# A change to a kernel

A Trainium2 kernel in Tile. Each change is traced through the code before it is run; then its result is given, and at the end why.

## The inputs

From the reference program:

~~~python
kernel_name = 'mk_recurrent_d1_jaxref_r4_9e49bf'
~~~

The reference program's inputs, by name, type and shape:

~~~text
L0_attn_hidden_states: float32 [4, 512, 512]
L0_attn_slope_rate: float32 [16, 1, 1]
L0_attn_w_qkv: float32 [6144, 512]
L0_attn_w_gate: float32 [2048, 512]
L0_attn_w_out: float32 [512, 2048]
L0_attn_norm_w: float32 [2048]
L0_ffn_router_weight: float32 [64, 512]
L0_ffn_router_bias: float32 [64]
L0_ffn_expert_bias: float32 [64, 512]
~~~

## The kernel

This version passes the check below. Parts that the changes do not touch are left out, as marked.

~~~python
from contextlib import ExitStack
import concourse.bass as bass
import concourse.tile as tile
from concourse import mybir
from concourse._compat import with_exitstack
from concourse.masks import make_identity
F32 = mybir.dt.float32
F32R = mybir.dt.float32r
AF = mybir.ActivationFunctionType
ALU = mybir.AluOpType
AX = mybir.AxisListType
P = 128
NH = 16
GH = 2
NG = NH // GH
PB = 2
# ... lines 17 to 19 left out
WARM = 24
PASSES = ((0, 0), (0, 1), (1, 0))
PRODUCTS = (
# ... lines 23 to 44 left out
):
    nc = tc.nc
    T, F = x.shape
    FC = F // P
    E = expert_b.shape[0]
    N = 512
    B = T // N
    NT = N // P
    KC = FC // 2
    VH = NH // 4
    VW = VH * P
    PSUM = bass.MemoryType.PSUM
# ... lines 57 to 64 stand in the diff
    ps_mm = pool(ctx, "ps_mm", 4, space=PSUM)
    ps_sc = pool(ctx, "ps_sc", 3, space=PSUM)
    ps_o = pool(ctx, "ps_o", 1, space=PSUM)
    def tok(b, t):
        return bass.ds(b * N + t * P, P)
    def split_hi(hi, src):
        nc.scalar.copy(hi, src)
    def split_lo(eng, lo, src, hi):
        eng.tensor_tensor(lo, src, hi.bitcast(F32), ALU.subtract)
    slopes = const.tile([P, NH], F32, tag="slopes", name="slopes")
    rb = const.tile([P, E], F32, tag="rb", name="rb")
    rw = const.tile([P, FC, E], F32, tag="rw", name="rw")
    nw = const.tile([P, NH], F32, tag="nw", name="nw")
    ident = const.tile([P, P], F32, tag="ident", name="ident")
# ... lines 79 to 92 stand in the diff
        for b in range(B) for h in range(NH)
    }
    def make_first():
        nc.gpsimd.memset(mhalf, -0.5)
        make_identity(nc, ident)
        nc.gpsimd.memset(ones, 1.0)
    def warm_up(n):
        ps = ps_o.tile([P, P], F32, tag="o", name="warm")
        for _ in range(n):
            nc.tensor.transpose(ps, ident, ident)
    def make_dist():
        nc.gpsimd.iota(
            dist[:, 0, :], pattern=[[-1, P]], base=0, channel_multiplier=1,
            allow_small_or_imprecise_dtypes=True,
        )
        nc.gpsimd.iota(
            dist[:, 1, :], pattern=[[-1, P]], base=-1, channel_multiplier=0,
# ... lines 110 to 123 stand in the diff
                d[:, 0, :], d[:, 0, :], pattern=[[1, P]],
# ... lines 125 to 145 stand in the diff
            dst, src, stats[b][:, t, 0:1], rstd[b][:, t : t + 1], ALU.subtract, ALU.mult
        )
    def rsqrt(dst, var, scale, eps, name):
        n = dst.shape[1]
        v = small.tile([P, NT], F32, tag="var", name=f"v_{name}")
        nc.vector.tensor_scalar(v[:, 0:n], var, scale, eps, ALU.mult, ALU.add)
        nc.gpsimd.tensor_tensor(dst, v[:, 0:n], mhalf[:, 0:n], ALU.pow)
    xts = {}
    def load_x(stage, b, t):
        xt = stage.tile([P, F], F32, tag="x", name=f"x_{b}_{t}")
        nc.sync.dma_start(out=xt, in_=x[tok(b, t), :])
        xts[b, t] = xt
    def layer_norm(b, t):
        xt = xts[b, t]
# ... lines 160 to 163 left out
        normalise(xt, xt, b, t)
    xfs = {}
    def transpose(stage, p, j, t):
        b = p * PB + j
        if j == 0:
            xfs[p, t] = stage.tile([P, PB, FC, P], F32, tag="xf", name=f"xf_{p}_{t}", bufs=2)
        pt = ps_sc.tile([P, FC, P], F32, tag="sc", name=f"pt_{b}_{t}")
# ... lines 171 to 198 stand in the diff
                ps, xfs[p, t][:, j, c, :], rw[:, c, :], start=(c == 0), stop=(c == FC - 1)
            )
        nc.vector.tensor_tensor(scores[b][:, t, :], ps, rb, ALU.add)
    def route(b):
        sc = scores[b]
        top = small.tile([P, NT], F32, tag="top", name=f"top_{b}")
        nc.vector.reduce_max(top, sc, axis=AX.X)
        nc.vector.tensor_tensor(sc, sc, top[:, :, None].to_broadcast([P, NT, E]), ALU.subtract)
        nc.scalar.activation(sc, sc, AF.Exp)
        den = small.tile([P, NT], F32, tag="den", name=f"den_{b}")
# ... lines 209 to 258 stand in the diff
            wa = wp.tile([P, 2, 2, w], F32R, tag="wa", name=f"wa_{n}")
            wb = wp.tile([P, 2, w], F32R, tag="wb", name=f"wb_{n}")
            ws = wp.tile([P, 2, 4, w], F32R, tag="ws", name=f"ws_{n}")
            self.of = {"A11": wa[:, :, 0], "A12": wa[:, :, 1], "A22": wb}
            self.of |= {f"S{i + 1}": ws[:, :, i] for i in range(4)}
            def part(w, src, eng):
                def do():
                    split_hi(w[:, 0], src)
                    split_lo(eng, w[:, 1], src, w[:, 0])
# ... lines 268 to 275 left out
    def unit(name, operands, c11, rest, after):
# ... lines 277 to 281 left out
        def add(dst, bank, what):
            nc.vector.tensor_tensor(dst, bank, what, ALU.add)
        for i, (wn, xn, k, first) in enumerate(PRODUCTS):
            if i < 3:
                banks[k] = ps_mm.tile([P, N], F32, tag="mm", name=f"u{k}_{name}")
            ps = banks[k]
            for c in range(KC):
                for n, (wi, xi) in enumerate(PASSES):
                    lhsT, rhs = operands(wn, xn, wi, xi, c)
                    nc.tensor.matmul(
                        ps, lhsT, rhs, start=(first and c == 0 and n == 0),
                        stop=(c == KC - 1 and n == len(PASSES) - 1),
                        skip_group_check=not first,
                    )
            if i == 0:
                nc.scalar.copy(temp("s1"), ps)
            elif i == 1:
                add(temp("a"), ps, s["s1"])
            elif i == 2:
                add(temp("e"), ps, s["a"])
            elif i == 3:
                c11(ps)
            else:
                dst, then = rest[i - 4]
                add(dst, ps, s["e" if i == 4 else "a"])
# ... lines 307 to 312 stand in the diff
        sg = wk.tile([P, N], F32, tag="sg", name=f"sg_{name}")
        nc.scalar.activation(sg, src, AF.Sigmoid)
        nc.vector.tensor_tensor(dst, src, sg, ALU.mult)
    def v_weights(p, g, rawp, sump, wp):
        def loads(raw):
            r = raw.rearrange("p i k (c w) -> p i (k c) w", c=KC)
            per = VH // GH
            return [
                (r[:, i, :, bass.ts(j, GH * P)], w_v[(2 * g + i) * per + j])
# ... lines 322 to 337 stand in the diff
        )
    qs, ks, gts, vin, dec, at, kd, qd, st = ({} for _ in range(9))
    def head_weights(p, name, a, b, pools):
        def loads(raw):
            return [
                (raw[:, i].rearrange("p k w -> p (k w)"), w_head[hd, kind])
# ... lines 344 to 382 stand in the diff
    def chunks(a):
        return a.rearrange("p (c m) -> p c m", m=P)
    def scores_qk(b, h, attp):
        s, d = (b, h), dec[b // PB, h]
        q, k = chunks(qs[s]), chunks(ks[s])
        pa = ps_sc.tile([P, NT, P], F32, tag="sc", name=f"sa_{b}_{h}")
        for c in range(NT):
            nc.tensor.matmul(pa[:, c], k[:, c], q[:, c], start=True, stop=True)
        pk = ps_sc.tile([P, NT - 1, P], F32, tag="sc", name=f"kt_{b}_{h}")
        for c in range(NT - 1):
            nc.tensor.transpose(pk[:, c], k[:, c], ident)
        at[s] = attp.tile([P, NT, P], F32, tag="at", name=f"at_{b}_{h}")
        nc.vector.tensor_tensor(
            at[s], pa, d[:, 0, None, :].to_broadcast([P, NT, P]), ALU.mult
        )
        kd[s] = attp.tile([P, NT - 1, P], F32, tag="kd", name=f"kd_{b}_{h}")
        nc.scalar.activation(kd[s], pk, AF.Copy, scale=kdecay[:, h : h + 1])
        qd[s] = attp.tile([P, NT - 1, P], F32, tag="qd", name=f"qd_{b}_{h}")
        nc.gpsimd.tensor_tensor(
# ... lines 402 to 408 stand in the diff
        for c in range(NT - 1):
            nc.tensor.matmul(ps[:, c], kd[s][:, c], v_of(b, h, c), start=True, stop=True)
        r = attp.tile([P, NT - 1, P], F32, tag="st", name=f"st_{b}_{h}")
        nc.scalar.copy(r[:, 0], ps[:, 0])
        for c in range(1, NT - 1):
            nc.vector.scalar_tensor_tensor(
# ... lines 415 to 423 stand in the diff
            if c > 0:
                nc.tensor.matmul(o, st[s][:, c - 1], qd[s][:, c - 1], start=False, stop=True)
        y = attp.tile([P, N], F32, tag="y", name=f"y_{b}_{h}")
# ... lines 427 to 445 stand in the diff
            nc.tensor.matmul(
# ... lines 447 to 511 stand in the diff
                layer_norm(p * PB + j, t)
# ... lines 513 to 658 stand in the diff
    import concourse.tile as _tile
    from concourse import mybir as _mybir
    from concourse.bass_utils import run_bass_kernel_spmd as _run
    a = {k.split("_", 2)[2]: _np.asarray(v) for k, v in inputs.items()}
    x = a["hidden_states"]
    F = x.shape[-1]
    FC = F // P
    wr = a["w_qkv"].reshape(NH, 3, P, FC, P)
# ... lines 667 to 669 left out
    w_o = a["w_out"].reshape(F, NG, GH, P).transpose(1, 3, 2, 0)
# ... lines 671 to 683 left out
    args = [
        nc.dram_tensor(k, v.shape, _mybir.dt.from_np(v.dtype), kind="ExternalInput").ap()
        for k, v in arrays.items()
    ]
    T = arrays["in_x_dram"].shape[0]
    args.append(nc.dram_tensor("out_dram", (T, F), F32, kind="ExternalOutput").ap())
# ... lines 690 to 694 left out
~~~

## The check

Each version is built for the chip and then run in the instruction-level simulator with its race detector on. The run must end, and the outputs must be finite and agree with the reference within bounds. A version can fail by a data race, a semaphore race, a deadlock, NaN or inf, wrong values, a read of memory that it has not written, or a refusal by the build. The simulator fills memory that was never written with NaN and refuses most reads of bytes that still belong to an earlier tile. Tile gives a tile its slot at its first write; tiles of one tag take their slots in the order in which the code first writes them, while other ready work may be reordered; a deadlock over slots is found when the kernel is built.

## Change 1, to the kernel above

~~~diff
--- before.py
+++ after.py
@@ -57,8 +57,11 @@
     DRAM = bass.MemoryType.DRAM
     def pool(stack, name, bufs=1, **kw):
         return stack.enter_context(tc.tile_pool(name=name, bufs=bufs, **kw))
+    def left(stack, name, bufs=1):
+        return pool(stack, name, bufs, side="left", reuse_waits="tile")
+    def right(stack, name, bufs=1):
+        return pool(stack, name, bufs, side="right", reuse_waits="tile")
     const = pool(ctx, "const")
-    xb = pool(ctx, "xb")
     wk = pool(ctx, "wk", 2)
     small = pool(ctx, "small", 4)
     dram = pool(ctx, "dram", space=DRAM)
@@ -79,14 +82,18 @@
     ones = const.tile([P, 1], F32, tag="ones", name="ones")
     mhalf = const.tile([P, NT], F32, tag="mhalf", name="mhalf")
     dist = const.tile([P, 2, P], F32, tag="dist", name="dist")
-    left = const.tile([P, 1], F32, tag="left", name="left")
+    rest_of = const.tile([P, 1], F32, tag="rest_of", name="rest_of")
     kdecay = const.tile([P, NH], F32, tag="kdecay", name="kdecay")
     bdecay = const.tile([P, NH], F32, tag="bdecay", name="bdecay")
-    ebs = const.tile([P, 2, F], F32R, tag="ebs", name="ebs")
     decay_d = [dram.tile([P, 2, P], F32, tag=f"decay{h}", name=f"decay_{h}") for h in range(NH)]
     v_d = {
         (b, g): dram.tile([NT, P, VW], F32, tag=f"v{b}_{g}", name=f"v_{b}_{g}")
         for b in range(B) for g in range(NH // VH)
+    }
+    xf_d = [dram.tile([P, PB, FC, P], F32, tag=f"xf{t}", name=f"xf_{t}") for t in range(NT)]
+    wT_d = [dram.tile([P, NT, P], F32, tag=f"wT{b}", name=f"wTd_{b}") for b in range(B)]
+    blocks_d = {
+        n: dram.tile([P, 2, KC, N], F32, tag=f"b{n}", name=f"bd_{n}") for _, n, _, _ in PRODUCTS
     }
     y_d = {
         (b, h): dram.tile([P, N], F32, tag=f"y{b}_{h}", name=f"y_{b}_{h}")
@@ -110,14 +117,15 @@
             allow_small_or_imprecise_dtypes=True,
         )
         nc.gpsimd.iota(
-            left, pattern=[[0, 1]], base=1 - P, channel_multiplier=1,
+            rest_of, pattern=[[0, 1]], base=1 - P, channel_multiplier=1,
             allow_small_or_imprecise_dtypes=True,
         )
         nc.gpsimd.tensor_scalar(dist[:, 0, :], dist[:, 0, :], 0.0, None, ALU.min)
-    def make_decays(stage):
-        nc.scalar.activation(kdecay, slopes, AF.Exp, scale=left[:, 0:1])
-        nc.scalar.activation(bdecay, slopes, AF.Exp, scale=-float(P))
-        for h in range(NH):
+    def make_decays(stage, hs):
+        if hs[0] == 0:
+            nc.scalar.activation(kdecay, slopes, AF.Exp, scale=rest_of[:, 0:1])
+            nc.scalar.activation(bdecay, slopes, AF.Exp, scale=-float(P))
+        for h in hs:
             d = stage.tile([P, 2, P], F32, tag="mkdecay", name=f"mkdecay_{h}", bufs=2)
             nc.scalar.activation(d, dist, AF.Exp, scale=slopes[:, h : h + 1])
             nc.gpsimd.affine_select(
@@ -125,21 +133,21 @@
                 compare_op=ALU.is_ge, fill=0.0, base=0, channel_multiplier=-1,
             )
             nc.sync.dma_start(out=decay_d[h], in_=d)
-    def load_eb(stage):
-        raw = stage.tile([P, F], F32, tag="x", name="raw_eb")
-        nc.sync.dma_start(out=raw[0:E, :], in_=expert_b)
-        nc.sync.dma_start(out=raw[E : 2 * E, :], in_=expert_b)
-        split_hi(ebs[:, 0, :], raw)
-        split_lo(nc.gpsimd, ebs[:, 1, :], raw, ebs[:, 0, :])
     stats = [const.tile([P, NT, 2], F32, tag=f"stats{b}", name=f"stats{b}") for b in range(B)]
     rstd = [const.tile([P, NT], F32, tag=f"rstd{b}", name=f"rstd{b}") for b in range(B)]
     rms = [const.tile([P, NT], F32, tag=f"rms{b}", name=f"rms{b}") for b in range(B)]
     sumw = [const.tile([P, NT], F32, tag=f"sumw{b}", name=f"sumw{b}") for b in range(B)]
-    BN = ("B11", "B21", "B22")
-    TN = ("T1", "T2", "T3", "T4")
-    bsum = xb.tile([P, len(BN), 2, KC, N], F32R, tag="bsum", name="bsum")
-    tsum = xb.tile([P, len(TN), 2, KC, N], F32R, tag="tsum", name="tsum")
-    blocks = {n: bsum[:, i] for i, n in enumerate(BN)} | {n: tsum[:, i] for i, n in enumerate(TN)}
+    xb_stack = ExitStack()
+    XN = [n for _, n, _, _ in PRODUCTS]
+    NX = 3
+    xa = pool(ctx, "xa")
+    xb = left(xb_stack, "xb")
+    blocks = {}
+    def block(p, i, xpool, slot):
+        n = XN[i]
+        blocks[p, n] = xpool.tile([P, 2, KC, N], F32R, tag=f"x{slot}", name=f"blk_{n}_{p}")
+    def load_block(p, i):
+        nc.sync.dma_start(out=blocks[p, XN[i]].bitcast(F32), in_=blocks_d[XN[i]])
     scores, wT, sq = {}, {}, {}
     def normalise(dst, src, b, t):
         nc.vector.tensor_scalar(
@@ -171,28 +179,42 @@
         for c in range(FC):
             nc.tensor.transpose(pt[:, c, :], xts[b, t][:, bass.ts(c, P)], ident)
         nc.scalar.copy(xfs[p, t][:, j], pt)
-    def combine(stage, p, t):
-        xf = xfs[p, t]
-        b11, b12, b21, b22 = xf[:, 0, 0:KC], xf[:, 1, 0:KC], xf[:, 0, KC:], xf[:, 1, KC:]
-        s = stage.tile([P, len(TN), KC, P], F32, tag="ts", name=f"ts_{p}_{t}", bufs=1)
-        sub = lambda d, a, b: nc.vector.tensor_tensor(d, a, b, ALU.subtract)
+    def halves(xf):
+        return xf[:, 0, 0:KC], xf[:, 1, 0:KC], xf[:, 0, KC:], xf[:, 1, KC:]
+    def split_blocks(p, t, eng, srcs):
+        for n, src in srcs:
+            blk = blocks[p, n][:, :, :, bass.ts(t, P)]
+            split_hi(blk[:, 0], src)
+            split_lo(eng, blk[:, 1], src, blk[:, 0])
+    def combine(stage, p, t, eng):
+        b11, b12, b21, b22 = halves(xfs[p, t])
+        s = stage.tile([P, 4, KC, P], F32, tag="ts", name=f"ts_{p}_{t}_{len(xfs)}", bufs=1)
+        sub = lambda d, a, b: eng.tensor_tensor(d, a, b, ALU.subtract)
         sub(s[:, 0], b12, b11)
         sub(s[:, 1], b22, s[:, 0])
         sub(s[:, 2], b22, b12)
         sub(s[:, 3], b21, s[:, 1])
-        bt, tt = bsum[:, :, :, :, bass.ts(t, P)], tsum[:, :, :, :, bass.ts(t, P)]
-        first = xf[:, 0].rearrange("p (k c) m -> p k c m", c=KC)
-        for hi, lo, src in (
-            (bt[:, 0:2, 0], bt[:, 0:2, 1], first),
-            (tt[:, :, 0], tt[:, :, 1], s),
-            (bt[:, 2, 0], bt[:, 2, 1], b22),
-        ):
-            split_hi(hi, src)
-            split_lo(nc.vector, lo, src, hi)
-    def logits(p, j, t):
+        split_blocks(p, t, eng, (
+            ("B11", b11), ("T2", s[:, 1]), ("T1", s[:, 0]), ("B21", b21), ("T3", s[:, 2]),
+            ("B22", b22), ("T4", s[:, 3]),
+        ))
+    def plain(p, t, eng):
+        b11, b12, b21, b22 = halves(xfs[p, t])
+        split_blocks(p, t, eng, (("B11", b11), ("T1", b12), ("B21", b21), ("B22", b22)))
+    def save_xf(t):
+        nc.sync.dma_start(out=xf_d[t], in_=xfs[0, t])
+    def load_xf(stage, t):
+        xfs[0, t] = stage.tile([P, PB, FC, P], F32, tag="xf", name=f"xf_again_{t}", bufs=2)
+        nc.sync.dma_start(out=xfs[0, t], in_=xf_d[t])
+    def save_blocks(t):
+        for n in XN:
+            nc.sync.dma_start(
+                out=blocks_d[n][:, :, :, bass.ts(t, P)], in_=blocks[1, n][:, :, :, bass.ts(t, P)].bitcast(F32),
+            )
+    def logits(stage, p, j, t):
         b = p * PB + j
         if t == 0:
-            scores[b] = wk.tile([P, NT, E], F32, tag="scores", name=f"scores_{b}")
+            scores[b] = stage.tile([P, NT, E], F32, tag="scores", name=f"scores_{b}")
         ps = ps_sc.tile([P, E], F32, tag="sc", name=f"lg_{b}_{t}")
         for c in range(FC):
             nc.tensor.matmul(
@@ -209,50 +231,61 @@
         nc.vector.reduce_sum(den, sc, axis=AX.X)
         nc.vector.reciprocal(den, den)
         nc.vector.tensor_tensor(sc, sc, den[:, :, None].to_broadcast([P, NT, E]), ALU.mult)
-    def route_best(b):
+    def route_best(stage, b):
         sc = scores[b]
         best = small.tile([P, NT, TOP_K], F32, tag="best", name=f"best_{b}")
-        rest = wk.tile([P, NT, E], F32, tag="sg", name=f"rest_{b}")
+        rest = stage.tile([P, NT, E], F32, tag="rest", name=f"rest_{b}", bufs=1)
         for t in range(NT):
             nc.vector.max(best[:, t, :], sc[:, t, :])
             nc.vector.match_replace(rest[:, t, :], best[:, t, :], sc[:, t, :], 0.0)
         nc.vector.reduce_sum(sumw[b], best, axis=AX.X)
         nc.vector.tensor_tensor(sc, sc, rest, ALU.subtract)
-    def route_split(b):
+    def route_split(stage, b):
         sc = scores[b]
         hi = small.tile([P, NT, E], F32R, tag="whi", name=f"whi_{b}", bufs=1)
-        both = wk.tile([P, NT, 2, E], F32, tag="sg", name=f"wboth_{b}")
+        both = stage.tile([P, NT, 2, E], F32, tag="both", name=f"wboth_{b}", bufs=1)
         nc.vector.tensor_copy(hi, sc)
         nc.vector.tensor_copy(both[:, :, 0, :], hi.bitcast(F32))
         nc.vector.tensor_tensor(both[:, :, 1, :], sc, hi.bitcast(F32), ALU.subtract)
         wT[b] = both
-    def route_transpose(b):
+    def route_transpose(stage, b):
         both = wT[b]
         pw = ps_sc.tile([P, NT, P], F32, tag="sc", name=f"pw_{b}")
         for t in range(NT):
             nc.tensor.transpose(pw[:, t, :], both[:, t].rearrange("p a e -> p (a e)"), ident)
-        wT[b] = wk.tile([P, NT, P], F32R, tag="wT", name=f"wT_{b}")
-        nc.scalar.copy(wT[b], pw)
+        w = stage.tile([P, NT, P], F32R, tag="wT", name=f"wT_{b}", bufs=1)
+        nc.scalar.copy(w, pw)
+        nc.sync.dma_start(out=wT_d[b], in_=w.bitcast(F32))
     class Weights:
         def __init__(self, name, width, rawp, sump, wp, loads):
             self.name, self.width = name, width
             self.rawp, self.sump, self.wp, self.loads = rawp, sump, wp, loads
+            self.of = {}
         def load(self):
             w = self.width
             self.raw = self.rawp.tile([P, 2, 2, w], F32, tag="raw", name=f"raw_{self.name}")
             for dst, src in self.loads(self.raw):
                 nc.sync.dma_start(out=dst, in_=src)
-        def sums(self):
-            w, r = self.width, self.raw
-            s = self.sump.tile([P, 4, w], F32, tag="sum", name=f"sum_{self.name}")
-            self.sum = s
-            g = nc.gpsimd.tensor_tensor
-            return [
-                lambda: g(s[:, 0], r[:, 1, 0], r[:, 1, 1], ALU.add),
-                lambda: g(s[:, 1], s[:, 0], r[:, 0, 0], ALU.subtract),
-                lambda: g(s[:, 2], r[:, 0, 0], r[:, 1, 0], ALU.subtract),
-                lambda: g(s[:, 3], r[:, 0, 1], s[:, 1], ALU.subtract),
-            ]
+        def sum_of(self, i, eng):
+            r = self.raw
+            if i == 0:
+                self.sum = self.sump.tile([P, 4, self.width], F32, tag="sum", name=f"sum_{self.name}")
+            s = self.sum
+            a, b, op = (
+                (r[:, 1, 0], r[:, 1, 1], ALU.add),
+                (s[:, 0], r[:, 0, 0], ALU.subtract),
+                (r[:, 0, 0], r[:, 1, 0], ALU.subtract),
+                (r[:, 0, 1], s[:, 1], ALU.subtract),
+            )[i]
+            eng.tensor_tensor(s[:, i], a, b, op)
+        def place(self, n):
+            self.of[n] = self.wp.tile([P, 2, self.width], F32R, tag="w", name=f"w_{n}_{self.name}")
+        def split_one(self, n, eng):
+            src = self.sum[:, int(n[1]) - 1] if n[0] == "S" else self.raw[:, int(n[1]) - 1, int(n[2]) - 1]
+            if n not in self.of:
+                self.place(n)
+            split_hi(self.of[n][:, 0], src)
+            split_lo(eng, self.of[n][:, 1], src, self.of[n][:, 0])
         def splits(self, lo_engines):
             w, r, s, wp = self.width, self.raw, self.sum, self.wp
             n = self.name
@@ -307,6 +340,24 @@
                 then(dst)
             for f in after[i]:
                 f()
+    def plain_unit(name, operands, sink, after):
+        for i in range(2):
+            ps = [ps_mm.tile([P, N], F32, tag="mm", name=f"d{i}{j}_{name}") for j in range(2)]
+            for k in range(2):
+                for j in range(2):
+                    xn = (("B11", "T1"), ("B21", "B22"))[k][j]
+                    for c in range(KC):
+                        for n, (wi, xi) in enumerate(PASSES):
+                            lhsT, rhs = operands(f"A{i + 1}{k + 1}", xn, wi, xi, c)
+                            nc.tensor.matmul(
+                                ps[j], lhsT, rhs, start=(k == 0 and c == 0 and n == 0),
+                                stop=(k == 1 and c == KC - 1 and n == len(PASSES) - 1),
+                            )
+                    if k == 1:
+                        sink(i, j, ps[j])
+                for fs in after[3 * i + k :][: 1 if k == 0 else 2 + i]:
+                    for f in fs:
+                        f()
     def nothing():
         return [[] for _ in PRODUCTS]
     def silu_of(dst, src, name):
@@ -322,16 +373,19 @@
                 for i in range(2) for j in range(per)
             ]
         return Weights(f"v_{p}_{g}", KC * VW, rawp, sump, wp, loads)
-    def v_unit(p, g, t, w, outp, after):
+    def v_unit(p, g, t, w, outp, after, direct=False):
         name = f"v_{p}_{g}_{t}"
         def operands(wn, xn, wi, xi, c):
-            return blocks[xn][:, xi, c, bass.ts(t, P)], w.of[wn][:, wi, bass.ts(c, VW)]
+            return blocks[p, xn][:, xi, c, bass.ts(t, P)], w.of[wn][:, wi, bass.ts(c, VW)]
         def sink(i, j):
             dst = outp.tile([P, VW], F32, tag="vout", name=f"vo{i}{j}_{name}")
             def then(src):
                 silu_of(dst, src, f"{i}{j}_{name}")
                 nc.sync.dma_start(out=v_d[p * PB + j, 2 * g + i][t], in_=dst)
             return dst, then
+        if direct:
+            plain_unit(name, operands, lambda i, j, ps: sink(i, j)[1](ps), after)
+            return
         unit(
             name, operands, lambda ps: sink(0, 0)[1](ps),
             [sink(1, 1), sink(0, 1), sink(1, 0)], after,
@@ -344,39 +398,38 @@
                 for i, (hd, kind) in enumerate((a, b))
             ]
         return Weights(f"{name}_{p}", KC * P, *pools, loads)
-    def head_operands(w):
+    def head_operands(p, w):
         def operands(wn, xn, wi, xi, c):
-            return w.of[wn][:, wi, bass.ts(c, P)], blocks[xn][:, xi, c]
+            return w.of[wn][:, wi, bass.ts(c, P)], blocks[p, xn][:, xi, c]
         return operands
     def qk_unit(p, h, w, attp, after):
         b0 = p * PB
         for j in range(PB):
-            qs[b0 + j, h] = attp.tile([P, N], F32, tag="q", name=f"q_{b0 + j}_{h}", bufs=4)
-            ks[b0 + j, h] = attp.tile([P, N], F32, tag="k", name=f"k_{b0 + j}_{h}", bufs=4)
+            qs[b0 + j, h] = attp.tile([P, N], F32, tag="q", name=f"q_{b0 + j}_{h}", bufs=3)
+            ks[b0 + j, h] = attp.tile([P, N], F32, tag="k", name=f"k_{b0 + j}_{h}", bufs=3)
         s = lambda d, k: (d, lambda src: silu_of(d, src, f"{k}_{p}_{h}"))
         unit(
-            f"qk_{p}_{h}", head_operands(w),
+            f"qk_{p}_{h}", head_operands(p, w),
             lambda ps: silu_of(qs[b0, h], ps, f"q0_{p}_{h}"),
             [s(ks[b0 + 1, h], "k1"), s(qs[b0 + 1, h], "q1"), s(ks[b0, h], "k0")], after,
         )
     def gate_unit(p, g, w, attp, after):
         b0, h = p * PB, g * GH
-        for j in range(PB):
-            for i in range(GH):
+        for i in range(GH):
+            for j in range(PB):
                 gts[b0 + j, h + i] = attp.tile([P, N], F32, tag="gate", name=f"gt_{b0 + j}_{h + i}", bufs=6)
         s = lambda d: (d, lambda src: nc.scalar.activation(d, src, AF.Sigmoid))
         unit(
-            f"g_{p}_{g}", head_operands(w),
+            f"g_{p}_{g}", head_operands(p, w),
             lambda ps: nc.scalar.activation(gts[b0, h], ps, AF.Sigmoid),
             [s(gts[b0 + 1, h + 1]), s(gts[b0 + 1, h]), s(gts[b0, h + 1])], after,
         )
-    def load_v(p, g, attp):
+    def load_v(p, h, attp):
         for j in range(PB):
             b = p * PB + j
-            vin[b, g] = attp.tile([P, NT, GH * P], F32, tag="vin", name=f"vin_{b}_{g}", bufs=4)
-            per = VH // GH
-            src = v_d[b, g // per].rearrange("t p w -> p t w")
-            nc.sync.dma_start(out=vin[b, g], in_=src[:, :, bass.ts(g % per, GH * P)])
+            vin[b, h] = attp.tile([P, NT, P], F32, tag="vin", name=f"vin_{b}_{h}", bufs=5)
+            src = v_d[b, h // VH].rearrange("t p w -> p t w")
+            nc.sync.dma_start(out=vin[b, h], in_=src[:, :, bass.ts(h % VH, P)])
     def load_decay(p, h, attp):
         dec[p, h] = attp.tile([P, 2, P], F32, tag="dec", name=f"dec_{p}_{h}", bufs=3)
         nc.sync.dma_start(out=dec[p, h], in_=decay_d[h])
@@ -402,7 +455,7 @@
             qd[s], q[:, 1:], d[:, 1, None, :].to_broadcast([P, NT - 1, P]), ALU.mult
         )
     def v_of(b, h, c):
-        return vin[b, h // GH][:, c, bass.ts(h % GH, P)]
+        return vin[b, h][:, c]
     def states(b, h, attp):
         s = (b, h)
         ps = ps_sc.tile([P, NT - 1, P], F32, tag="sc", name=f"ss_{b}_{h}")
@@ -415,9 +468,9 @@
                 r[:, c], r[:, c - 1], bdecay[:, h : h + 1], ps[:, c], ALU.mult, ALU.add
             )
         st[s] = r
-    def attend(b, h, attp):
+    def attend(b, h, attp, psum=(ps_o, "o")):
         s = (b, h)
-        po = ps_o.tile([P, N], F32, tag="o", name=f"o_{b}_{h}")
+        po = psum[0].tile([P, N], F32, tag=psum[1], name=f"o_{b}_{h}")
         for c in range(NT):
             o = chunks(po)[:, c]
             nc.tensor.matmul(o, v_of(b, h, c), at[s][:, c], start=True, stop=(c == 0))
@@ -427,19 +480,19 @@
         nc.vector.scalar_tensor_tensor(y, po, nw[:, h : h + 1], gts[s], ALU.mult, ALU.mult)
         nc.sync.dma_start(out=y_d[s], in_=y)
         if h == 0:
-            sq[b] = wk.tile([P, N], F32, tag="sqs", name=f"sqs_{b}")
+            sq[b] = attp.tile([P, N], F32, tag="sqs", name=f"sqs_{b}")
             nc.scalar.activation(sq[b], po, AF.Square)
         else:
-            s1 = wk.tile([P, N], F32, tag="sqt", name=f"sq_{b}_{h}", bufs=1)
+            s1 = attp.tile([P, N], F32, tag="sqt", name=f"sq_{b}_{h}", bufs=1)
             nc.scalar.activation(s1, po, AF.Square)
             nc.gpsimd.tensor_tensor(sq[b], sq[b], s1, ALU.add)
     def attention(p, h, attp):
         b0, b1 = p * PB, p * PB + 1
         f = lambda g, b: [lambda: g(b, h, attp)]
-        return [
-            [], f(scores_qk, b1), f(scores_qk, b0), f(states, b1), f(states, b0),
-            f(attend, b1), f(attend, b0),
+        now = [
+            [], f(scores_qk, b1), f(scores_qk, b0), f(states, b1), f(states, b0), f(attend, b1), [],
         ]
+        return now, f(attend, b0)
     def sum_squares(b):
         ps = ps_sc.tile([P, NT], F32, tag="sc", name=f"ssq_{b}")
         for t in range(NT):
@@ -447,65 +500,62 @@
                 ps[:, t : t + 1], sq[b][:, bass.ts(t, P)], ones, start=True, stop=True
             )
         rsqrt(rms[b], ps, 1.0 / (NH * P), RMS_EPS, f"rms{b}")
-    gates = {}
+    gates, ebs = {}, []
+    def load_eb(outp):
+        raw = outp.tile([P, F], F32, tag="x", name="raw_eb")
+        nc.sync.dma_start(out=raw[0:E, :], in_=expert_b)
+        nc.sync.dma_start(out=raw[E : 2 * E, :], in_=expert_b)
+        ebs.append(outp.tile([P, 2, F], F32R, tag="ebs", name="ebs", bufs=1))
+        split_hi(ebs[0][:, 0, :], raw)
+        split_lo(nc.gpsimd, ebs[0][:, 1, :], raw, ebs[0][:, 0, :])
+    def load_wT(b, outp):
+        wT[b] = outp.tile([P, NT, P], F32R, tag="wT", name=f"wTin_{b}", bufs=2)
+        nc.sync.dma_start(out=wT[b].bitcast(F32), in_=wT_d[b])
     def ffn(b, t, outp):
-        u = outp.tile([P, F], F32, tag="u", name=f"u_{b}_{t}", bufs=NT)
+        u = outp.tile([P, F], F32, tag="u", name=f"u_{b}_{t}")
         normalise(u, xts[b, t], b, t)
         pu = ps_sc.tile([P, F], F32, tag="sc", name=f"pu_{b}_{t}")
         for i in range(2):
-            nc.tensor.matmul(pu, wT[b][:, t, :], ebs[:, i, :], start=(i == 0), stop=(i == 1))
+            nc.tensor.matmul(pu, wT[b][:, t, :], ebs[0][:, i, :], start=(i == 0), stop=(i == 1))
         nc.vector.scalar_tensor_tensor(u, u, sumw[b][:, t : t + 1], pu, ALU.mult, ALU.add)
         sg = wk.tile([P, F], F32, tag="sg", name=f"sgu_{b}_{t}")
         nc.scalar.activation(sg, u, AF.Sigmoid)
         nc.gpsimd.tensor_tensor(u, u, sg, ALU.mult)
         gates[b, t] = u
-    def o_load(b, h, op):
+    wos = {}
+    def load_y(b, h, op):
         y = op.tile([P, N], F32, tag="yin", name=f"yin_{b}_{h}")
         nc.sync.dma_start(out=y, in_=y_d[b, h])
-        w = op.tile([P, F], F32, tag="woin", name=f"woin_{b}_{h}")
-        nc.sync.dma_start(out=w, in_=w_o[h // GH][:, h % GH, :])
-        return y, w
-    def o_split(b, h, op, loaded):
-        y, w = loaded
+        return y
+    def split_y(b, h, op, y):
         yr = op.tile([P, 2, N], F32R, tag="yr", name=f"yr_{b}_{h}")
         split_hi(yr[:, 0], y)
         split_lo(nc.vector, yr[:, 1], y, yr[:, 0])
-        wr = op.tile([P, 2, F], F32R, tag="wr", name=f"wr_{b}_{h}")
+        return yr
+    def load_wo(h, op):
+        w = op.tile([P, F], F32, tag="woin", name=f"woin_{h}")
+        nc.sync.dma_start(out=w, in_=w_o[h // GH][:, h % GH, :])
+        return w
+    def split_wo(h, wop, w):
+        wr = wop.tile([P, 2, F], F32R, tag=f"wr{h}", name=f"wr_{h}", bufs=1)
         split_hi(wr[:, 0], w)
         split_lo(nc.gpsimd, wr[:, 1], w, wr[:, 0])
-        return yr, wr
+        wos[h] = wr
     def finish(b, t, ps):
         u, xt = gates[b, t], xts[b, t]
+        last = b == B - 1
         nc.vector.scalar_tensor_tensor(u, ps, rms[b][:, t : t + 1], u, ALU.mult, ALU.mult)
-        nc.gpsimd.tensor_tensor(u, u, xt, ALU.add)
-        nc.sync.dma_start(out=out[tok(b, t), :], in_=u)
-    def o_head(pos, h, parts, t):
-        yr, wr = parts
+        (nc.vector if last else nc.gpsimd).tensor_tensor(u, u, xt, ALU.add)
+        (nc.scalar if last and t % 2 else nc.sync).dma_start(out=out[tok(b, t), :], in_=u)
+    def o_head(pos, h, yr, t):
         for n, (wi, yi) in enumerate(PASSES):
             nc.tensor.matmul(
-                pos[t], yr[:, yi, bass.ts(t, P)], wr[:, wi],
+                pos[t], yr[:, yi, bass.ts(t, P)], wos[h][:, wi],
                 start=(h == 0 and n == 0), stop=(h == NH - 1 and n == len(PASSES) - 1),
             )
-    AHEAD = 2
-    def o_phase(b, op, loaded, between, following):
-        pos = [ps_mm.tile([P, F], F32, tag="mm", name=f"po_{b}_{t}") for t in range(NT)]
-        parts = {0: o_split(b, 0, op, loaded.pop(0))}
-        for h in range(NH):
-            if h + AHEAD < NH:
-                loaded.append(o_load(b, h + AHEAD, op))
-            elif following is not None:
-                loaded.append(o_load(following, h + AHEAD - NH, op))
-            if h + 1 < NH:
-                parts[h + 1] = o_split(b, h + 1, op, loaded.pop(0))
-            if h == 1:
-                sum_squares(b)
-            mine = parts.pop(h)
-            for t in range(NT):
-                o_head(pos, h, mine, t)
-                if h == NH - 1:
-                    finish(b, t, pos[t])
-            for f in between[h]:
-                f()
+    NP = B // PB
+    NV = NH // VH // 2
+    NP_FIRST = 2
     def prepare(stage, p, t):
         def norms():
             for j in range(PB):
@@ -513,146 +563,227 @@
         def turn():
             for j in range(PB):
                 transpose(stage, p, j, t)
-        def rest():
-            combine(stage, p, t)
+            if p == 0:
+                save_xf(t)
+        def sums():
+            if p == 0 and t < NP_FIRST:
+                plain(p, t, nc.vector if t == 0 else nc.gpsimd)
+            else:
+                combine(stage, p, t, nc.gpsimd)
+        def route_logits():
             for j in range(PB):
-                logits(p, j, t)
-        return [norms, turn, rest]
+                logits(stage, p, j, t)
+        return [norms, turn, sums, route_logits]
+    def h_units(p, stack):
+        if "raw" not in hpools:
+            hpools.update({n: right(stack, f"h{n}", k) for n, k in (("raw", 2), ("sum", 1), ("w", 2))})
+        pools = hpools.values()
+        units = []
+        for g in range(NG):
+            units.append(("g", g, head_weights(p, f"g{g}", (g * GH, 2), (g * GH + 1, 2), pools)))
+            for h in range(g * GH, g * GH + GH):
+                units.append(("qk", h, head_weights(p, f"qk{h}", (h, 0), (h, 1), pools)))
+        return units
+    hpools = {}
+    def weight_steps(w, after):
+        for i in range(4):
+            after[i // 2].append(lambda i=i: w.sum_of(i, nc.gpsimd))
+        def split(i):
+            if i == 0:
+                w.parts = w.splits((nc.gpsimd,) * 4)
+            w.parts[i]()
+        for i in range(4):
+            after[2 + i].append(lambda i=i: split(i))
     def load_pair(stage, p, t):
         for j in range(PB):
             load_x(stage, p * PB + j, t)
-    def routing(b):
-        return [lambda: route(b), lambda: route_best(b), lambda: route_split(b), lambda: route_transpose(b)]
-    NV = NH // VH // 2
-    def v_phase(p, before, then_open):
-        pass
-    prev = None
-    for p in range(B // PB):
-        vw_stack, vs_stack = ExitStack(), ExitStack()
-        vwp = pool(vw_stack, f"vw{p}", side="right", reuse_waits="tile")
-        stage = pool(vs_stack, f"stage{p}", 4, reuse_waits="tile")
-        vrp = pool(vs_stack, f"vraw{p}", reuse_waits="tile")
-        vsp = pool(vs_stack, f"vsum{p}", reuse_waits="tile")
-        vout = pool(vw_stack, f"vout{p}", 3, side="right", reuse_waits="tile")
-        w = v_weights(p, 0, vrp, vsp, vwp)
-        w.load()
-        if p == 0:
-            load_pair(stage, 0, 0)
-            nc.scalar.dma_start(out=slopes, in_=slope.to_broadcast([P, NH]))
-            nc.sync.dma_start(out=rw, in_=router_w)
-            nc.sync.dma_start(out=rb, in_=router_b.to_broadcast([P, E]))
-            nc.sync.dma_start(out=nw, in_=norm_w)
-            load_pair(stage, 0, 1)
-            make_first()
-            warm_up(WARM)
-            steps = prepare(stage, p, 0)
-        sums, lows = w.sums(), (nc.gpsimd,) * 4
-        splits = w.splits(lows)
-        if p == 0:
-            steps[0]()
-        splits[0]()
-        for f in sums:
-            f()
-        if p == 0:
-            steps[1]()
-            steps[2]()
-        for f in splits[1:]:
-            f()
-        for g in range(NV):
+    hw_stack, ha_stack, o_stack = ExitStack(), ExitStack(), ExitStack()
+    vw_stack, vs_stack = ExitStack(), ExitStack()
+    stage = right(vs_stack, "stage", 4)
+    rawp, sump = right(vs_stack, "vraw"), right(vs_stack, "vsum")
+    vwp, vout = left(vw_stack, "vw", 8), left(vw_stack, "vout", 3)
+    ws = [v_weights(0, g, rawp, sump, vwp) for g in range(NV)]
+    load_pair(stage, 0, 0)
+    ws[0].load()
+    load_pair(stage, 0, 1)
+    nc.scalar.dma_start(out=slopes, in_=slope.to_broadcast([P, NH]))
+    nc.scalar.dma_start(out=rw, in_=router_w)
+    nc.scalar.dma_start(out=rb, in_=router_b.to_broadcast([P, E]))
+    nc.scalar.dma_start(out=nw, in_=norm_w)
+    make_first()
+    warm_up(WARM)
+    for i, n in enumerate(XN):
+        block(0, i, xa if i < NX else xb, i)
+        blocks[1, n] = blocks[0, n]
+    for n in ["A21"] + [n for n, _, _, _ in PRODUCTS]:
+        ws[0].place(n)
+    steps = prepare(stage, 0, 0)
+    steps[0]()
+    ws[0].split_one("A11", nc.vector)
+    steps[1]()
+    ws[0].split_one("A12", nc.gpsimd)
+    steps[2]()
+    ws[0].split_one("A21", nc.vector)
+    ws[0].split_one("A22", nc.gpsimd)
+    steps[3]()
+    tiles = [(p, t) for p in range(NP) for t in range(NT)]
+    again = [(p, t) for p in reversed(range(NP)) for t in range(NT)]
+    n1 = len(tiles)
+    for k, (p, t) in enumerate(tiles + again):
+        g, after = k // n1, nothing()
+        if k + 1 < n1:
+            if k + 2 < n1:
+                after[0].append(lambda k=k: load_pair(stage, *tiles[k + 2]))
+            p1, t1 = tiles[k + 1]
+            for i, f in zip((0, 2, 3, 5), prepare(stage, p1, t1)):
+                after[i].append(f)
+        if k < NP_FIRST:
+            for i in range(2 * k, 2 * k + 2):
+                after[2 * (i % 2)].append(lambda i=i: ws[0].sum_of(i, nc.gpsimd))
+            for i, n in enumerate((("S1", "S2"), ("S3", "S4"))[k]):
+                after[2 * i + 1].append(lambda n=n: ws[0].split_one(n, nc.gpsimd))
+        if k == n1 // 2:
+            after[0].append(make_dist)
+            ws[1].load()
+        if n1 - 3 <= k < n1 - 1:
+            for i in range(2):
+                n = 2 * (k - n1 + 3) + i
+                after[2 * i + 1].append(lambda n=n, i=i: ws[1].sum_of(n, nc.vector if i else nc.gpsimd))
+        if k == n1 - 1:
+            order = [n for n, _, _, _ in PRODUCTS]
+            for i, n in enumerate(order):
+                eng = nc.gpsimd if i % 2 else nc.vector
+                after[max(i - 1, 0)].append(lambda n=n, eng=eng: ws[1].split_one(n, eng))
+        if n1 <= k < n1 + NT:
+            after[0].append(lambda t=t: save_blocks(t))
+            after[1].append(lambda t=t: load_xf(stage, t))
+            hs = range(4 * t, 4 * t + 4)
+            after[3].append(lambda hs=hs: make_decays(stage, hs))
+        if n1 < k <= n1 + NT:
+            after[2].append(lambda t=k - n1 - 1: combine(stage, 0, t, nc.gpsimd))
+        if 0 <= k - 6 < 2 * B:
+            b, half = divmod(k - 6, 2)
+            for i, f in enumerate(((route, route_best), (route_split, route_transpose))[half]):
+                a = (b,) if f is route else (stage, b)
+                after[4 * i + 1].append(lambda f=f, a=a: f(*a))
+        if k == 2 * n1 - 1:
+            vs_stack.close()
+            todo = [(p, *u) for p in range(NP) for u in h_units(p, hw_stack)]
+            todo[0][3].load()
+            todo[1][3].load()
+            weight_steps(todo[0][3], after)
+        v_unit(p, g, t, ws[g], vout, after, k < NP_FIRST)
+    vw_stack.close()
+    attp = right(ha_stack, "att", 2)
+    xc = None
+    parts, ys, ow = [], [], []
+    load_v(0, 0, attp)
+    load_decay(0, 0, attp)
+    pending, later = None, []
+    nu = len(todo) // NP
+    for i, (p, kind, n, w) in enumerate(todo):
+        after = nothing()
+        after[0] += later
+        later = []
+        if i + 2 < len(todo):
+            todo[i + 2][3].load()
+        if i + 1 < len(todo):
+            weight_steps(todo[i + 1][3], after)
+        if pending is not None:
+            now, later = attention(*pending, attp)
+            for j, fs in enumerate(now):
+                after[j] += fs
+            if pending[1] == NH - 1:
+                later += [lambda b=b: sum_squares(b) for b in range(PB)]
+            pending = None
+        if nu - len(XN) + NX <= i < nu:
+            if xc is None:
+                xc = right(ha_stack, "xc")
+            m = i - (nu - len(XN) + NX)
+            block(1, m, xc, m)
+            load_block(1, m)
+        if i == nu - 1:
+            for m in range(NX):
+                def again(m=m):
+                    block(1, len(XN) - NX + m, xa, m)
+                    load_block(1, len(XN) - NX + m)
+                after[m].append(again)
+        if i == nu:
+            xb_stack.close()
+            op = left(o_stack, "o", 2)
+        if i == len(todo) - 1:
+            for h in range(2):
+                ys.append(load_y(0, h, op))
+                ow.append(load_wo(h, op))
+            after[6].append(lambda: parts.append(split_y(0, 0, op, ys.pop(0))))
+            after[6].append(lambda: split_wo(0, op, ow.pop(0)))
+        if kind == "g":
+            gate_unit(p, n, w, attp, after)
+        else:
+            qk_unit(p, n, w, attp, after)
+            pending = (p, n)
+            if n + 1 < NH or p + 1 < NP:
+                nxt = (p, n + 1) if n + 1 < NH else (p + 1, 0)
+                load_v(*nxt, attp)
+                load_decay(*nxt, attp)
+    b1, b0 = B - 1, B - 2
+    h = NH - 1
+    last_steps = [
+        [lambda: scores_qk(b1, h, attp), lambda: scores_qk(b0, h, attp)],
+        [lambda: states(b1, h, attp), lambda: states(b0, h, attp)],
+        [lambda: attend(b1, h, attp), lambda: attend(b0, h, attp, (ps_sc, "sc"))],
+        [lambda: sum_squares(b0), lambda: sum_squares(b1)],
+    ]
+    late_stack = ExitStack()
+    late = None
+    steps = [(b, h) for b in range(B) for h in range(NH)]
+    TAIL = 3
+    pos = {}
+    for f in later:
+        f()
+    for i, (b, h) in enumerate(steps):
+        last = b == B - 1
+        if i == len(last_steps) - 1:
+            ha_stack.close()
+            hw_stack.close()
+            late = right(late_stack, "late", 5)
+            load_eb(late)
+        if i + 2 < len(steps):
+            b2, h2 = steps[i + 2]
+            ys.append(load_y(b2, h2, late or op))
+            if b2 == 0:
+                ow.append(load_wo(h2, late or op))
+        if i + 1 < len(steps):
+            b2, h2 = steps[i + 1]
+            parts.append(split_y(b2, h2, late or op, ys.pop(0)))
+            if b2 == 0:
+                split_wo(h2, op if h2 < 4 else late, ow.pop(0))
+        if h == 0:
             for t in range(NT):
-                after = nothing()
-                if p == 0 and g == 0 and t + 1 < NT:
-                    if t + 2 < NT:
-                        after[0].append(lambda t=t: load_pair(stage, p, t + 2))
-                    for i, f in zip((0, 3, 6), prepare(stage, p, t + 1)):
-                        after[i].append(f)
-                if p == 0 and g == 1 and t == 0:
-                    after[0].append(make_dist)
-                    after[1].append(lambda: load_eb(stage))
-                    after[2].append(lambda: make_decays(stage))
-                if g == 1 and t in (1, 2):
-                    for i, f in zip((0, 1, 2, 4), routing(p * PB + t - 1)):
-                        after[i].append(f)
-                if g + 1 < NV and t == NT - 1:
-                    nxt = v_weights(p, g + 1, vrp, vsp, vwp)
-                    nxt.load()
-                    for i, f in zip((1, 2, 3, 4), nxt.sums()):
-                        after[i].append(f)
-                v_unit(p, g, t, w, vout, after)
-            if g + 1 < NV:
-                for f in nxt.splits(lows):
-                    f()
-                w = nxt
-        vs_stack.close()
-        vw_stack.close()
-        hw_stack, ha_stack = ExitStack(), ExitStack()
-        wpools = [
-            pool(hw_stack, f"h{n}{p}", bufs, reuse_waits="tile")
-            for n, bufs in (("raw", 2), ("sum", 2), ("w", 2))
-        ]
-        attp = pool(ha_stack, f"att{p}", 2, side="right", reuse_waits="tile")
-        todo = []
-        for g in range(NG):
-            todo.append(("g", g, head_weights(p, f"g{g}", (g * GH, 2), (g * GH + 1, 2), wpools)))
-            for h in range(g * GH, g * GH + GH):
-                todo.append(("qk", h, head_weights(p, f"qk{h}", (h, 0), (h, 1), wpools)))
-        lows = (nc.gpsimd, nc.gpsimd, nc.gpsimd, nc.gpsimd)
-        for i in range(2):
-            todo[i][2].load()
-        for f in todo[0][2].sums() + todo[0][2].splits(lows):
-            f()
-        load_v(p, 0, attp)
-        load_decay(p, 0, attp)
-        pending = None
-        for i, (kind, n, w) in enumerate(todo):
-            after = nothing()
-            if i + 2 < len(todo):
-                todo[i + 2][2].load()
-            if i + 1 < len(todo):
-                nxt = todo[i + 1][2]
-                sums = nxt.sums()
-                after[0] += sums[0:2]
-                after[1] += sums[2:4]
-                for j, f in zip((2, 3, 4, 5), nxt.splits(lows)):
-                    after[j].append(f)
-            if pending is not None:
-                for j, fs in enumerate(attention(p, pending, attp)):
-                    after[j] += fs
-                pending = None
-            if kind == "g":
-                gate_unit(p, n, w, attp, after)
-                if n + 1 < NG:
-                    load_v(p, n + 1, attp)
-            else:
-                qk_unit(p, n, w, attp, after)
-                pending = n
-                if n + 1 < NH:
-                    load_decay(p, n + 1, attp)
-        hw_stack.close()
-        o_stack = ExitStack()
-        op = pool(o_stack, f"o{p}", 3, reuse_waits="tile")
-        ostage = pool(o_stack, f"ostage{p}", 5, reuse_waits="tile")
-        b0 = p * PB
-        for fs in attention(p, pending, attp):
-            for f in fs:
+                pos[t] = ps_mm.tile([P, F], F32, tag="mm", name=f"po_{b}_{t}")
+        if not last or h < NH - TAIL:
+            yr = parts.pop(0)
+            for t in range(NT):
+                o_head(pos, h, yr, t)
+                if h == NH - 1:
+                    finish(b, t, pos[t])
+        elif h == NH - 1:
+            for t in range(NT):
+                for k, yr in enumerate(parts):
+                    o_head(pos, NH - TAIL + k, yr, t)
+                finish(b, t, pos[t])
+        if i < len(last_steps):
+            for f in last_steps[i]:
                 f()
-        ha_stack.close()
-        loaded = [o_load(b0, h, op) for h in range(AHEAD)]
-        for j in range(PB):
-            b = b0 + j
-            between = [[] for _ in range(NH)]
-            for t in range(NT):
-                between[t].append(lambda t=t, b=b: load_x(ostage, b, t))
-                between[4 + 2 * t].append(lambda t=t, b=b: ffn(b, t, op))
-            o_phase(b, op, loaded, between, b + 1 if j + 1 < PB else None)
-        if p + 1 < B // PB:
-            with ExitStack() as pstack:
-                nstage = pool(pstack, f"nstage{p}", 4, reuse_waits="tile")
-                for t in range(NT):
-                    load_pair(nstage, p + 1, t)
-                    for f in prepare(nstage, p + 1, t):
-                        f()
-        o_stack.close()
+        if late is not None:
+            if h == 3:
+                load_wT(b, late)
+            if 3 <= h and h % 2 and (h - 3) // 2 < NT:
+                load_x(late, b, (h - 3) // 2)
+            if 6 <= h and h % 2 == 0 and (h - 6) // 2 < NT:
+                ffn(b, (h - 6) // 2, late)
+    late_stack.close()
+    o_stack.close()
 def kernel(**inputs):
     import numpy as _np
     import concourse.bacc as _bacc
~~~

### Trace

1. Hunks in order.
 - The pool helpers `left` and `right` arrive and the old `xb` pool goes.
 - `left` the tile becomes `rest_of`. `ebs` leaves `const`. DRAM tiles `xf_d`, `wT_d`, `blocks_d` arrive.
 - `make_decays` takes head ranges.
 - Blocks become seven tiles, three in `xa` and four in `xb`.
 - `combine` is split up; `plain`, `save_xf`, `load_xf`, `save_blocks` are new; `scores` and the routing tiles move to `stage`.
 - `Weights` gains `sum_of`, `place`, `split_one`.
 - `plain_unit` is new and uses tag `mm`.
 - `q`/`k` drop to 3 bufs, `vin` is per head with 5, and `sqs`/`sqt` move to `attp`.
 - `attention` defers `attend(b0)`.
 - The output phase keeps `wos` for all heads.
 - The main loop is rewritten.

2. Sizes. `2 * E` rows fill P, so E=64. F=512, FC=4, KC=2, NT=4, and a `[P, F]` PSUM tile fits one bank. B=4 is taken from the pairs, so NP=2 and n1=8. PSUM is 4+3+1 = 8 banks, unchanged.

3. `plain_unit`. The slices `after[3*i+k:]` give [0:1], [1:3], [3:4], [4:7], so all seven lists run once. Banks: two `mm` tiles per i, each with one `start` at k=0, c=0, n=0, in separate banks, so no `first_mm` clears the other's bits. The math is A_ik times X_kj with X=(B11, T1=b12; B21, B22), and `plain` writes `("T1", b12)`. A21 is placed and split before the loop. The values are right.

4. Blocks over the v loop. k=3 prepares (1,0) and writes slice 0, last read at k=0. k=8+t runs `save_blocks(t)` and k=9+t runs `combine(stage, 0, t)`, while `v_unit(0,1,t)` runs at k=12+t. For t=3, the combine is at k=12 and the use at k=15. Group 1 needs all seven blocks, and `combine` writes all seven, including t=0,1 that were plain before. This closes.

5. `xf` slots (2). `load_xf(2)` at k=10 needs the slot of `xf_again_0`, whose last reader is `combine` at k=9. Free. The `ts` names differ through `len(xfs)`.

6. `vw` with 8 slots: ws[0] holds 8 tiles. At k=7, splits 0 and 1 of ws[1] follow product 0 and need A21's slot (dead after k=1) and product 0's slot. Split i then follows product i-1, whose weight has just died. Split 6 comes after product 5. No cycle. `ws[1].load()` at k=4 follows the last ws[0] raw reader at k=1. Sums 0..3 come at k=5,6.

7. Routing: b=0 at k=6,7 and b=3 at k=12,13. The logits of (1,3) come at k=6. `a = (b,) if f is route else (stage, b)` matches the signatures. `stage` closes at k=15, whose `after` holds only head-weight steps. This closes.

8. F32R through DRAM. `blocks[...].bitcast(F32)` and `wT[b].bitcast(F32)` make both DMA sides F32. The Trainium skill's DMA page says a float32r destination casts and casting needs SWDGE; with the bitcast there is no cast. The bytes saved were already rounded. Whether a builder check asks that a matmul's F32R operand be written by an F32R producer is not stated by the Trainium skill. It stays open.

9. Space, v phase, in KiB. const 3.6, sg 4, small about 2.2, blocks 56. stage 31 (x 8, xf 8, ts 4, scores 4, mkdecay 2, rest 1, both 2, wT 2). raw and sum 32, vw 64, vout 6: 198.8 plus the `temp` tiles X, whose pool is left out. The earlier version's same phase: 7.6+16+2.2+56+22+32+56+6 = 197.8+X, and it fits in 208. So X is at most about 10; three single tiles would give 6 and a total of 204.8. Head phase: 9.8+56+40+60+32 = 197.8+X. It fits unless X exceeds 9.

10. Attention slots. `vin`: at the load of head h+1, live are (b0,h-1) deferred plus two of h, and two new make 5. `gate`: at g1, live are the two of head 1 plus four new, 6. `at`/`qd`/`st`: the deferred attend is in `after[0]`, ahead of the next `scores_qk` in `after[1]`. `q` with 3: one is free, and the other two die at `after[1]`/`after[2]`, before products 3 and 5. `sqs`: sq[0], sq[1] are read in unit nu+1, sq[3] is written from nu+2 and sq[2] from nu+3. All close.

11. Block reload. For i=20..23, `block(1, m, xc, m)` takes m=0..3. At i=23, `xa` x0..x2 are retaken after products 0..2, their last p=0 readers. `xb` closes at i=24. `head_operands(p, w)` keys by p. Closes.

12. Output phase. `last_steps` has four entries. At i=3 the loop first runs `ha_stack.close()` and opens `late`; at the end of the same trip it runs `sum_squares(b0)` and `sum_squares(b1)`, which read `sq[b]`, now `attp.tile(... tag="sqs")`. Do these reads come after the close? Yes. In the earlier version `sq` lay in `wk`. Are the bytes lost? Releases are generated after tracing and depend on all accessors of a tile, and with `reuse_waits="tile"` a `late` tile over those bytes waits for that tile's release. Does a cycle arise? `sum_squares` needs sq, `ones`, a `sc` bank, `var`, `mhalf` and `rms`; none depends on `late`. So reads and overwrites can be ordered. If instead the builder rejects an access after its pool closes, or puts the release at the close, this is the failure; the printed lines do not settle it.

13. Correction to the scale of step 12: `sqs` sits roughly 90 KiB into the closed region, 40 KiB of h pools plus late att tags. If tags are laid out in first-use order, the `late` tiles there would be later `wr` ones, written well after trip 3. That makes an early overwrite less likely.

14. Remaining checks. `late`: x 10, ebs 4, wT 4, u 10, yin 10, yr 20, woin 10, wr4..15 48 = 116, which fits. `op` holds wr0..3, and h2<4 goes to `op`; h2=4 first splits at i=3, when `late` exists. The tail: at h=13,14 of the last b, `yr` tiles stay in `parts`; three live plus nothing further fit in 5. `finish` reads gates from `ffn` at h=6..12 and xts from h=3..9. The order of `start` (h=0) and `stop` (h=15) holds.

15. Weighing. The one suspicious access is the read of `sq` after `ha_stack.close()`; it is closed by releases that depend on every accessor together with `reuse_waits="tile"`. If that fails, a read of released bytes is met first, and next comes a builder check on F32R written by DMA. The forecast is a pass, held with little margin.

Verdict before the run: it passes the check (chance of passing: 56 in 100).

### Result

The version deadlocked.

~~~text
DeadlockException: Deadlock detected!
Tile q_3_1_5932 (needed by I-6046, InstTensorTensor from kernel.py::316) is waiting for a slot of tag 'q' of pool 'att' (bufs=3); all of that tag's slots are held by q_2_0_5805, q_2_1_5930, q_3_0_5807.
Tile o_2_0_6097 (needed by I-6098, InstMatmult from kernel.py::476) is waiting for a slot of tag 'o' of pool 'ps_o' (bufs=1); all of that tag's slots are held by o_3_0_6052.
If the tiles on a line above must be live at the same time, raise bufs= for their tag or give some of them another tag.
  line 821, in kernel: with _tile.TileContext(nc) as tc:
~~~

## Trying a fix

The message's first tile line has `q_3_1` waiting while `q_2_0`, `q_3_0` and `q_2_1` hold all 3 slots of `q`. Step 10 counted the head-0 tiles as dead after `after[2]`. The new `last_steps` lambdas read `h` only when called, and `for i, (b, h) in enumerate(steps)` has rebound it by then. So trip 0 calls `scores_qk(b1, 0, attp)` and `scores_qk(b0, 0, attp)`, not head 15. These late reads keep `q_3_0` and `q_2_0` alive past `q_3_1`, which comes first in the code. The second line, `o_2_0` behind `o_3_0` in the one `o` slot, is likely a consequence. Trips 1 and 2 likewise take heads 1 and 2. A repair must fix head 15; a fourth slot would leave wrong heads. `b0` and `b1` are not rebound, and the other printed loop lambdas bind the loop variables that they read.

~~~diff
--- before.py
+++ after.py
@@ -728,9 +728,9 @@
                 load_decay(*nxt, attp)
     b1, b0 = B - 1, B - 2
-    h = NH - 1
+    hl = NH - 1
     last_steps = [
-        [lambda: scores_qk(b1, h, attp), lambda: scores_qk(b0, h, attp)],
-        [lambda: states(b1, h, attp), lambda: states(b0, h, attp)],
-        [lambda: attend(b1, h, attp), lambda: attend(b0, h, attp, (ps_sc, "sc"))],
+        [lambda: scores_qk(b1, hl, attp), lambda: scores_qk(b0, hl, attp)],
+        [lambda: states(b1, hl, attp), lambda: states(b0, hl, attp)],
+        [lambda: attend(b1, hl, attp), lambda: attend(b0, hl, attp, (ps_sc, "sc"))],
         [lambda: sum_squares(b0), lambda: sum_squares(b1)],
     ]
~~~

`hl` is never rebound, so head 0's `q` tiles die at `after[1]` and `after[2]`, before `q_3_1` is written after product 5; three slots then suffice. No tile or byte is added. The remaining risk is a fault the deadlock hid: `sum_squares` still reads `sq` after `ha_stack.close()`. Tracing got past that read, and overlapping tiles wait for the last use, so it should hold. Unprinted pools and the F32R loads leave some doubt. Chance of passing: 82 in 100.

The patched version passed the check.

The run confirms the cause and cures the fault: head 15 is now computed. One more `q` slot would have left the calls at the wrong heads, and by the slot counts it would not have built either, since the late reads hold `k` and `kd` tiles too (not run). It gives up nothing of the change, and no other printed lambda needs the same mending. The read of `sq` after `ha_stack.close()` passed too. How `o_2_0` hung on the blocked `q` tile stays a likely reading, not tested alone. The patched version was not run on a chip.

## Why change 1 failed

The rule is Python's scoping: a lambda reads a free name of its enclosing function when it is called. Tile's release rule turns that into a deadlock, since a tile gives up its slot only after all its accessors. The late `scores_qk` cannot be moved up: its `sc` tiles come after those of head 1 in their tag, and `sa_3_1` needs `q_3_1`. Before the change the last head's steps came from `attention(p, pending, attp)`, whose parameter held the head, and they ran at once, before any loop rebound a name they read.

On a chip. The build stops while the instructions are being ordered, so no program exists and nothing reaches a chip.

The trace in hindsight. Step 12 looked at this loop and said "`last_steps` has four entries", then examined only the fourth, which uses no `h`. Evaluating `h` at trip 0, where `steps[0]` is (0, 0), would have shown head 0.

Step 10 counted only the readers inside the head loop. Its "All close" is false beyond `q` as well: the late `scores_qk` also reads both `k` tiles of head 0 (`bufs=3`), and the late `states` reads both `kd` tiles of head 1, which are all the slots of that tag (`bufs` 2 from the pool). Of the tags that the step lists, the late `attend` reads both `at`, both `qd` and both `st` tiles of head 2, again all the slots of each.

Step 14 passed over a further result: no call computes head 15 for batches 2 and 3, so `y_d[2, 15]` and `y_d[3, 15]` would be loaded unwritten had the build ended (not run).

Step 15 was wrong to call the read of `sq` "the one suspicious access": the first three entries of the same list held the fault, and the patched version passes with that read unchanged. The builder check on F32R written by DMA, left open in step 8, did not stop it either.

To carry over. When a lambda is stored and called later, evaluate each free name as it stands at the call. A rebound head index adds late readers, which must be counted against the `bufs` of every tile they touch.
